# A change to a kernel

A Trainium2 kernel in raw Bass. Each change is traced through the code before it is run; then its result is given, and at the end why.

## The inputs

From the reference program:

~~~python
kernel_name = 'mk_adaln_ffn_d2_seqx_r4_42d1ac'
~~~

The reference program's inputs, by name, type and shape:

~~~text
x: float32 [16, 256, 256]
condB_zX: float32 [16]
condB_zY: float32 [16]
condB_zR: float32 [16]
itok_B_0_8: int32 [16]
L0_ffn_W_fc: float32 [1024, 256]
L0_ffn_b_fc: float32 [1024]
L0_ffn_A_fc: float32 [16, 256]
L0_ffn_B_fc: float32 [1024, 16]
L0_ffn_W_proj: float32 [256, 1024]
L0_ffn_b_proj: float32 [256]
L0_ffn_A_proj: float32 [16, 1024]
L0_ffn_B_proj: float32 [256, 16]
L1_cond_W1: float32 [10, 256, 64]
L1_cond_b1: float32 [10, 64]
L1_cond_W2: float32 [10, 64, 256]
L1_cond_b2: float32 [10, 256]
L1_cond_gamma: float32 [10, 256]
L1_cond_beta: float32 [10, 256]
L1_ffn_W_qkv: float32 [256, 768]
L1_ffn_b_qkv: float32 [768]
L1_ffn_W_gate: float32 [256, 8]
L1_ffn_b_gate: float32 [8]
L1_ffn_W_experts: float32 [8, 256, 256]
L1_ffn_b_experts: float32 [8, 256]
~~~

## The kernel

This version passes the check below. Parts that the changes do not touch are left out, as marked.

~~~python
from contextlib import ExitStack
import concourse.bass as bass
from concourse import mybir
ALU = mybir.AluOpType
ACT = mybir.ActivationFunctionType
AX = mybir.AxisListType
F32 = mybir.dt.float32
F32R = mybir.dt.float32r
BF16 = mybir.dt.bfloat16
I32 = mybir.dt.int32
P = 128
B, S, D = 16, 256, 256
F = 1024
H, HD = 16, 16
E = 8
# ... lines 16 to 18 left out
BT = 2
TOK = BT * S
STEPS = B // BT
NT = TOK // P
DC = D // P
FC = F // P
NH = BT * H
NG = NH // 4
VW = HD + 1
QMAX, QMIN = 127.0, -128.0
MAGIC = 1.5 * 2.0**23
LN_EPS = 1e-5
# ... lines 31 to 57 stand in the diff
    eng.wait_ge(sem, value)
def block_kernel(nc, a, out):
    scr = nc.dram_tensor("qk_parts", (2, 3, D, TOK), BF16, kind="Internal").ap()
    ctx = ExitStack()
    with ctx:
        top = [(nc.sbuf_base + 63) // 64 * 64]
        def sb(name, shape, dt=F32, at=None):
            n = 1
            for s in shape[1:]:
                n *= s
            n = (n * (2 if dt == BF16 else 4) + 63) // 64 * 64
            if at is None:
                at = top[0]
                top[0] += n
            t = nc.alloc_sbuf_tensor_at(name, shape, dt, offset=at)
            return t
# ... lines 74 to 77 left out
        def sem(name):
            return ctx.enter_context(nc.semaphore(name))
        ident = sb("ident", [P, P])
# ... lines 81 to 85 left out
        bex = sb("bex", [64, D], F32R)
        bias_cols = sb("bias_cols", [P, 12])
# ... lines 88 to 95 stand in the diff
        qk_parts = sb("qk_parts_sb", [P, 3, 4, TOK], BF16, at=h_at)
        qk_at = region(2 * H * TOK * 2)
        qs = sb("qs", [P, H, TOK], BF16, at=qk_at)
        ks = sb("ks", [P, H, TOK], BF16, at=qk_at + H * TOK * 2)
        act_h, act_l = sb("act_h", [P, DC, TOK], F32R), sb("act_l", [P, DC, TOK], F32R)
        x = sb("x", [P, NT, D + 2])
        u_at, d_at, t_at = region(4096), region(4096), region(4096)
        up = sb("up", [P, NT, D], at=u_at)
        wraw = sb("wraw", [P, 2, BT, D], at=u_at)
        y = sb("y", [P, NT, D], at=u_at)
        dn = sb("dn", [P, NT, D], at=d_at)
# ... lines 107 to 112 stand in the diff
        acc = sb("acc", [P, NT, D])
# ... lines 114 to 120 stand in the diff
        rden = sb("rden", [P, 2, 4, 1])
        nm = sb("nm", [P, 4, 2])
        bc = sb("bc", [P, BT, 3, D])
        w1_h, w1_l = sb("w1_h", [P, BT, DC, P], F32R), sb("w1_l", [P, BT, DC, P], F32R)
        w2_h, w2_l = sb("w2_h", [P, BT, D], F32R), sb("w2_l", [P, BT, D], F32R)
        b1c = sb("b1c", [P, BT])
        st = sb("st", [P, NT, 6])
        mv = sb("mv", [P, NT, 2])
        ve, rsd, rst = sb("ve", [P, NT]), sb("rsd", [P, NT]), sb("rst", [P, NT])
        lg, ge, gt, g2 = (sb(n, [P, NT, E]) for n in ("lg", "ge", "gt", "g2"))
        eq, s1, s2, cmb = (sb(n, [P, NT, E]) for n in ("eq", "s1", "s2", "cmb"))
# ... lines 132 to 144 left out
        b_fcn = sb("b_fcn", [P, FC, R], at=qk_at + 23616)
        b_pjn = sb("b_pjn", [P, DC, R], at=qk_at + 24128)
        bt_pj = sb("bt_pj", [R, D], at=qk_at + 24256)
        bias_rows = sb("bias_rows", [12, P], at=qk_at + 25600)
        bex_raw = sb("bex_raw", [64, D], at=qk_at + 26112)
# ... lines 150 to 160 stand in the diff
        bex_loaded = sem("bex_loaded")
        bex_zeroed = sem("bex_zeroed")
# ... lines 163 to 171 left out
        v_step = sem("v_step")
        p_step = sem("p_step")
# ... lines 174 to 179 stand in the diff
        h_ready = sem("h_ready")
        x1_ready = sem("x1_ready")
        xb2_ready = sem("xb2_ready")
        lang_loaded = sem("lang_loaded")
        lang_split = sem("lang_split")
# ... lines 185 to 191 stand in the diff
        parts_ready = sem("parts_ready")
        scr_written = sem("scr_written")
        qk_loaded = [sem(f"qk_loaded{b}") for b in range(BT)]
# ... lines 195 to 198 left out
        moe_added = sem("moe_added")
        gen_full = sem("gen_full")
        main_step = sem("main_step")
        att_step = sem("att_step")
        s_ready = sem("s_ready")
# ... lines 204 to 216 stand in the diff
        DONE = {}
        for c in range(DC):
            DONE[("CT", c)] = (at_ready, 3 * DC, c)
            DONE[("XT", c)] = (at_ready, 3 * DC, DC + c)
            DONE[("ZT", c)] = (at_ready, 3 * DC, 2 * DC + c)
        for f in range(FC):
            DONE[("FC", f)] = (g_ready, FC, f)
        for t in range(NT):
            DONE[("PJ", t)] = (x1_ready, NT, t)
# ... lines 226 to 234 stand in the diff
            eng.wait_ge(gen_full, k * NU + UNITS.index(unit) + 1)
# ... lines 236 to 243 stand in the diff
            sp.dma_start(wfc_n[:], a["L0_ffn_W_fc"].rearrange("(c p) d -> p c d", p=P)).then_inc(w_loaded, 16)
            sp.dma_start(a_fc[:], a["L0_ffn_A_fc"]).then_inc(lora_loaded, 16)
            sp.dma_start(b_fcn[:], a["L0_ffn_B_fc"].rearrange("(c p) r -> p c r", p=P)).then_inc(lora_loaded, 16)
            sp.dma_start(wpj_n[:], a["L0_ffn_W_proj"].rearrange("(c p) f -> p c f", p=P)).then_inc(w_loaded, 16)
            sp.dma_start(a_pj[:], a["L0_ffn_A_proj"]).then_inc(lora_loaded, 16)
            sp.dma_start(b_pjn[:], a["L0_ffn_B_proj"].rearrange("(c p) r -> p c r", p=P)).then_inc(lora_loaded, 16)
            sp.dma_start(bias_rows[0:8, :], a["L0_ffn_b_fc"].rearrange("(c p) -> c p", p=P)).then_inc(bias_loaded, 16)
            sp.dma_start(bias_rows[8:12, :], a["L1_ffn_b_qkv"][0:2 * D].rearrange("(c p) -> c p", p=P)).then_inc(bias_loaded, 16)
            for dst, src in ((bpj_bc[:], a["L0_ffn_b_proj"]), (bvg_bc[:, 0:D], a["L1_ffn_b_qkv"][2 * D:3 * D]),
                             (bvg_bc[:, D:D + E], a["L1_ffn_b_gate"])):
                sp.dma_start(dst, src.partition_broadcast(P)).then_inc(bias_loaded, 16)
            for i, n in enumerate(("condB_zX", "condB_zY", "condB_zR")):
                sp.dma_start(z_all[:, i, :], a[n].partition_broadcast(P)).then_inc(bias_loaded, 16)
            sp.dma_start(wqkv_n[:], a["L1_ffn_W_qkv"].rearrange("(c p) n -> p c n", p=P)).then_inc(rest_loaded, 16)
            sp.dma_start(wg_n[:], a["L1_ffn_W_gate"].rearrange("(c p) n -> p c n", p=P)).then_inc(rest_loaded, 16)
            for c in range(DC):
                sp.dma_start(wex_n[:, c], a["L1_ffn_W_experts"][:, c * P:(c + 1) * P, :].rearrange("e p f -> p e f"))\
                    .then_inc(rest_loaded, 16)
            sp.wait_ge(bex_zeroed, 1)
# ... lines 263 to 271 stand in the diff
                                         min_val=0, max_val=L - 1)
                    w1 = a["L1_cond_W1"][bass.ds(lang, 1)].rearrange("l (c p) a -> p (l c) a", p=P)
                    w2 = a["L1_cond_W2"][bass.ds(lang, 1)].rearrange("l a h -> (l a) h")
                    b1 = a["L1_cond_b1"][bass.ds(lang, 1)].rearrange("l a -> a l")
                    for half in range(2):
                        sp.dma_start(wraw[:, 0, b].rearrange("p (c m) -> p c m", c=DC)[:, :, half * A:(half + 1) * A], w1)\
                            .then_inc(lang_loaded, 16)
                        sp.dma_start(wraw[half * A:(half + 1) * A, 1, b], w2).then_inc(lang_loaded, 16)
                        with nc.allow_non_contiguous_dma(reason="one bias for each partition"):
                            sp.dma_start(b1c[half * A:(half + 1) * A, b:b + 1], b1).then_inc(lang_loaded, 16)
# ... lines 282 to 298 stand in the diff
                        for c in range(8):
                            sp.dma_start(dst[16 * c:16 * c + 16, :, b * S:(b + 1) * S],
# ... lines 301 to 313 stand in the diff
            nc.gpsimd.memset(bex_raw[:], 0.0).then_inc(bex_zeroed, 1)
            pool.wait_ge(p_step, 1)
            nc.gpsimd.affine_select(out=ident[:], in_=ident[:], compare_op=ALU.not_equal, fill=1.0, base=0,
# ... lines 317 to 319 left out
            nc.gpsimd.memset(val[:], 0.0).then_inc(p_step, 1)
            pool.wait_ge(p_step, 2)
            nc.gpsimd.memset(val[:, :, 0:H * VW].rearrange("p t (h w) -> p t h w", w=VW)[:, :, :, HD:VW], 1.0)
            nc.gpsimd.memset(cs[:].bitcast(F32), 0.0).then_inc(consts_made, 1)
            for i in range(2):
# ... lines 325 to 333 stand in the diff
                def link(ins):
                    n[0] += 1
                    ins.then_inc(p_step, 1)
                    pool.wait_ge(p_step, base + n[0])
                    settle(pool, "pool")
                wait(pool, x1_ready, k * NT)
# ... lines 340 to 344 left out
                wait(pool, at_ready, k * 3 * DC)
                settle(pool, "pool")
                for b in range(BT):
                    t0, t1 = 2 * b, 2 * b + 1
                    pool.dma_start(up[1:P, t0], xs[b, 0:P - 1]).then_inc(x_loaded, 16)
                    pool.dma_start(up[0:1, t0], xs[b, 1:2]).then_inc(x_loaded, 16)
                    pool.dma_start(up[:, t1], xs[b, P - 1:2 * P - 1]).then_inc(x_loaded, 16)
                    pool.dma_start(dn[:, t0], xs[b, 1:P + 1]).then_inc(x_loaded, 16)
                    pool.dma_start(dn[0:P - 1, t1], xs[b, P + 1:2 * P]).then_inc(x_loaded, 16)
                    pool.dma_start(dn[P - 1:P, t1], xs[b, 2 * P - 2:2 * P - 1]).then_inc(x_loaded, 16)
                nc.gpsimd.tensor_copy(z_cur[:], z_all[:, :, bass.ds(k * BT, BT)])
                pool.wait_ge(x_loaded, 16 * 14 * (k + 1))
                settle(pool, "pool")
# ... lines 358 to 392 stand in the diff
                main(k)
        @block.tensor
        def _(pe):
            def mm(o, l, r, start=True, stop=True):
                return pe.matmul(o, l, r, start=start, stop=stop)
# ... lines 398 to 404 left out
            def bank():
                wait(pe, setup_ev, job[0] - 7)
# ... lines 407 to 417 left out
            pe.wait_ge(bias_loaded, 16 * 8)
            o = bank()
            pe.transpose(o[:, 0:12], bias_rows[:], ident[0:12, 0:12]).then_inc(setup_pe, 1)
# ... lines 421 to 440 left out
            for f2 in range(FC // 2):
                o = bank()
                for i in range(2):
                    f = 2 * f2 + i
                    for c in range(DC):
                        ins = pe.transpose(o[:, i * D + c * P:i * D + (c + 1) * P],
                                           tq1[:, c * F + f * P:c * F + (f + 1) * P], ident[:])
                ins.then_inc(setup_pe, 1)
            pe.wait_ge(setup_ev, job[0])
            pe.wait_ge(wts_ready, 1)
# ... lines 451 to 466 stand in the diff
                    else:
                        pe.wait_ge(z_ready, (k + 1) * NT)
                        src = y
                    for t in range(NT):
                        ins = pe.transpose(o[:, t * P:(t + 1) * P], src[:, t, i * P:(i + 1) * P], ident[:])
                elif kind == "FC":
                    pe.wait_ge(at_ready, k * 3 * DC + DC)
# ... lines 474 to 476 left out
                elif kind == "PJ":
                    pe.wait_ge(h_ready, (k + 1) * FC)
# ... lines 479 to 482 left out
                elif kind == "A1":
                    pe.wait_ge(at_ready, k * 3 * DC + 2 * DC)
# ... lines 485 to 490 left out
                elif kind == "A2":
# ... lines 492 to 494 left out
                    ins = mm(o[:, 0:D], rs[:, tok], w2_l[:, i // 2], False, True)
                elif kind == "V":
                    pe.wait_ge(at_ready, (k + 1) * 3 * DC)
                    tok = slice(i * P, (i + 1) * P)
                    for c in range(DC):
# ... lines 500 to 505 stand in the diff
                elif kind == "CB":
                    pe.wait_ge(comb_ready, k + 1)
                    settle(pe, "pe")
                    for t in range(NT):
                        ins = pe.transpose(o[0:64, t * P:(t + 1) * P], cs[:, t].bitcast(F32), ident[:])
# ... lines 511 to 521 left out
            def scores(j, n):
# ... lines 523 to 536 stand in the diff
                                           prob[:, n % 2, qt, kt * P:(kt + 1) * P], ident[:])
                ins.then_inc(pt_full, 1)
# ... lines 539 to 575 stand in the diff
        def _(act):
            def hi(dst, src):
                nc.scalar.activation(dst, src, ACT.Copy).then_inc(hi_ready, 1)
# ... lines 579 to 583 left out
            for c in range(DC):
                for half in range(2):
                    act.wait_ge(setup_pe, 12 + 2 * c + half + 1)
                    hi(wfc_h[:, c, half * 512:(half + 1) * 512], banks[(12 + 2 * c + half) % 8][:])
            for f2 in range(FC // 2):
                act.wait_ge(setup_pe, 16 + f2 + 1)
                hi(wpj_h[:, 2 * f2:2 * f2 + 2], banks[(16 + f2) % 8][:].rearrange("p (f o) -> p f o", f=2))
# ... lines 591 to 597 stand in the diff
                    full(act, k, u)
                    wait(act, h_ready, k * FC + i - 1)
                    signal(nc.scalar.activation(gel[:, i % 2], psum(u)[:], ACT.Gelu, bias=bias_cols[:, i:i + 1]), u)
                elif kind == "A1":
                    full(act, k, u)
                    act.wait_ge(lang_loaded, 16 * 18 * (k + 1))
                    for b in range(BT):
                        tok = slice(b * S, (b + 1) * S)
                        ins = nc.scalar.activation(r1[:, tok], psum(u)[:, tok], ACT.Relu, bias=b1c[:, b:b + 1])
                    signal(ins, u)
# ... lines 608 to 615 stand in the diff
                elif kind == "CB":
                    full(act, k, u)
                    signal(nc.scalar.activation(cbt[:], psum(u)[0:64, :], ACT.Copy), u)
            def exps(j, n):
# ... lines 620 to 642 stand in the diff
        def _(dve):
            n0 = [0]
            def link0(ins):
                n0[0] += 1
                ins.then_inc(v_step, 1)
                dve.wait_ge(v_step, n0[0])
            for half in range(2):
                dve.wait_ge(setup_pe, half + 1)
                nc.vector.tensor_copy(bt_fc[:, half * 512:(half + 1) * 512], banks[half][0:R, :]).then_inc(setup_ev, 1)
            dve.wait_ge(setup_pe, 3)
            nc.vector.tensor_copy(bt_pj[:], banks[2][0:R, 0:D]).then_inc(setup_ev, 1)
            dve.wait_ge(setup_pe, 4)
# ... lines 655 to 660 stand in the diff
                                        apply_absolute_value=True).then_inc(amax_part, 1)
            def quantized(i, w, low_rank):
                dve.wait_ge(amax_all, i + 1)
                m = amax[:, 2 + i:3 + i]
                link0(nc.vector.tensor_scalar(m, m, 1.0 / QMAX, None, ALU.mult))
# ... lines 666 to 673 left out
                for jb in range(4):
                    b = 4 + 4 * i + jb
                    dve.wait_ge(setup_pe, b + 1)
                    dst = (tq2 if i == 0 else tq1)
                    ins = nc.vector.scalar_tensor_tensor(dst[:, jb * 512:(jb + 1) * 512], banks[b % 8][:], 2.0,
# ... lines 679 to 682 left out
            dve.sem_inc(eff_ready, 1)
            quantized(1, wpj_n, 1)
            dve.sem_inc(eff_ready, 1)
# ... lines 686 to 689 left out
            for jb in range(8):
                dve.wait_ge(hi_ready, 4 + jb + 1)
                o = banks[(12 + jb) % 8]
                if jb < 4:
                    c, half = divmod(jb, 2)
                    w = slice(half * 512, (half + 1) * 512)
                    ins = nc.vector.tensor_tensor(wfc_l[:, c, w], o[:], wfc_h[:, c, w].bitcast(F32), ALU.subtract)
                else:
                    f = 2 * (jb - 4)
                    ins = nc.vector.tensor_tensor(wpj_l[:, f:f + 2], o[:].rearrange("p (f o) -> p f o", f=2),
                                                  wpj_h[:, f:f + 2].bitcast(F32), ALU.subtract)
                ins.then_inc(setup_ev, 1)
            nc.vector.tensor_tensor(wex_l[:], wex_n[:], wex_h[:].bitcast(F32), ALU.subtract)
            dve.wait_ge(bex_loaded, 64)
            link0(nc.vector.tensor_copy(bex[:], bex_raw[:]))
            nc.vector.tensor_tensor(bex[32:64], bex_raw[32:64], bex[32:64].bitcast(F32), ALU.subtract)\
# ... lines 706 to 715 stand in the diff
                ins.then_inc(main_step, 1)
# ... lines 717 to 724 stand in the diff
                    dve.wait_ge(g_ready, k * FC + i + 1)
                    link(k, nc.vector.tensor_copy(hid_h[:, i], gel[:, i % 2]))
                    nc.vector.tensor_tensor(hid_l[:, i], gel[:, i % 2], hid_h[:, i].bitcast(F32), ALU.subtract)\
                        .then_inc(h_ready, 1)
                elif kind == "PJ":
# ... lines 730 to 732 left out
                elif kind == "A1":
                    dve.wait_ge(r1_ready, k + 1)
                    link(k, nc.vector.tensor_copy(rs[:], r1[:]))
                    nc.vector.tensor_tensor(rs[A:P], r1[A:P], rs[A:P].bitcast(F32), ALU.subtract).then_inc(rs_ready, 1)
# ... lines 737 to 744 left out
                elif kind == "V":
                    full(dve, k, u)
                    nc.vector.tensor_tensor(val[:, i, 0:H * VW].rearrange("p (h w) -> p h w", w=VW)[:, :, 0:HD],
                                            o[:, 0:D].rearrange("p (h d) -> p h d", d=HD),
                                            bvg_bc[:, 0:D].rearrange("p (h d) -> p h d", d=HD), ALU.add)
# ... lines 750 to 776 stand in the diff
                return v.unsqueeze(2).to_broadcast([P, NT, E])
            def gate_shift(k):
                dve.wait_ge(v_ready, (k + 1) * NT)
                link(k, nc.vector.tensor_reduce(gm[:], lg[:], AX.X, ALU.max))
                nc.vector.tensor_tensor(lg[:], lg[:], wide(gm[:]), ALU.subtract).then_inc(lg_ready, 1)
            def gate_top2(k):
                dve.wait_ge(ge_ready, k + 1)
                link(k, nc.vector.tensor_reduce(gm[:], ge[:], AX.X, ALU.add))
                link(k, nc.vector.reciprocal(gm[:], gm[:]))
                link(k, nc.vector.tensor_tensor(gt[:], ge[:], wide(gm[:]), ALU.mult))
                for g, s in ((gt, s1), (g2, s2)):
                    link(k, nc.vector.tensor_reduce(gm[:], g[:], AX.X, ALU.max))
                    link(k, nc.vector.tensor_tensor(eq[:], g[:], wide(gm[:]), ALU.is_equal))
                    link(k, nc.vector.tensor_tensor(eq[:], eq[:], rank_row[:].unsqueeze(1).to_broadcast([P, NT, E]),
                                                    ALU.mult))
                    link(k, nc.vector.tensor_reduce(gm[:], eq[:], AX.X, ALU.max))
                    link(k, nc.vector.tensor_tensor(s[:], eq[:], wide(gm[:]), ALU.is_equal))
                    if g is gt:
                        link(k, nc.vector.scalar_tensor_tensor(g2[:], s1[:], -2.0, gt[:], ALU.mult, ALU.add))
                link(k, nc.vector.tensor_tensor(s1[:], s1[:], s2[:], ALU.add))
                link(k, nc.vector.tensor_tensor(cmb[:], s1[:], gt[:], ALU.mult))
                nc.vector.tensor_copy(cs[:, :, 0:E], cmb[:])
                link(k, nc.vector.tensor_copy(cs[:, :, 32:32 + E], cmb[:]))
                nc.vector.tensor_tensor(cs[:, :, E:2 * E], cmb[:], cs[:, :, 0:E].bitcast(F32), ALU.subtract)
                nc.vector.tensor_tensor(cs[:, :, 32 + E:32 + 2 * E], cmb[:], cs[:, :, 0:E].bitcast(F32), ALU.subtract)\
                    .then_inc(comb_ready, 1)
            def split_languages(k):
                dve.wait_ge(lang_loaded, 16 * 18 * (k + 1))
                w1 = wraw[:, 0].rearrange("p b (c m) -> p b c m", c=DC)
                nc.vector.tensor_copy(w1_h[:], w1)
                link(k, nc.vector.tensor_copy(w2_h[:], wraw[:, 1]))
                nc.vector.tensor_tensor(w1_l[:], w1, w1_h[:].bitcast(F32), ALU.subtract)
                nc.vector.tensor_tensor(w2_l[:], wraw[:, 1], w2_h[:].bitcast(F32), ALU.subtract).then_inc(lang_split, 1)
            def normalize(k):
                link(k, nc.vector.tensor_scalar(ve[:], mv[:, :, 1], LN_EPS, None, ALU.add))
                link(k, nc.vector.tensor_scalar(rsd[:].bitcast(I32), ve[:].bitcast(I32), -0.5, RSQRT_SEED,
                                                ALU.mult, ALU.add))
                for _ in range(4):
                    link(k, nc.vector.scalar_tensor_tensor(rst[:], rsd[:], -0.5, rsd[:], ALU.mult, ALU.mult))
# ... lines 816 to 830 stand in the diff
                s[0] += 1
                ins.then_inc(att_step, 1)
                dve.wait_ge(att_step, j * A_STEP + s[0])
# ... lines 834 to 875 stand in the diff
        "L0_ffn_B_fc", "L0_ffn_W_proj", "L0_ffn_b_proj", "L0_ffn_A_proj", "L0_ffn_B_proj", "L1_cond_W1",
# ... lines 877 to 891 left out
~~~

## The check

Each version is built for the chip and then run in the instruction-level simulator with its race detector on. The run must end, and the outputs must be finite and agree with the reference within bounds. A version can fail by a data race, a semaphore race, a deadlock, NaN or inf, wrong values, a read of memory that it has not written, or a refusal by the build. The simulator fills memory that was never written with NaN and refuses most reads of bytes that still belong to an earlier tile.

## Change 1, to the kernel above

~~~diff
--- before.py
+++ after.py
@@ -31,27 +31,40 @@
 RSQRT_SEED = 1597463007.0
 Q_PART = (0, 0, 1, 1, 0, 2, 1, 2)
 K_PART = (0, 1, 0, 1, 2, 0, 2, 1)
-FFN_UNITS = [("CT", c) for c in range(DC)] + [("FC", f) for f in range(FC)]
-MID_UNITS = (
-    [("PJ", t) for t in range(NT)]
+FREE_WORK = [("W", 0), ("ST", 0), ("SPLIT", 0), ("LN", 0)]
+SLOTTED = (
+    [("W", 0), ("ST", 0)]
+    + [("CT", c) for c in range(DC)]
+    + [("FC", f) for f in range(FC)]
+    + [("PJ", t) for t in range(NT)]
     + [("XT", c) for c in range(DC)]
-    + [("A1", 0)]
+    + [("SPLIT", 0), ("A1", 0)]
     + [("A2", t) for t in range(NT)]
+    + [("LN", 0)]
     + [("ZT", c) for c in range(DC)]
+    + [("QK", m) for m in range(4)]
+    + [("V", t) for t in range(NT)]
 )
-END_UNITS = [("V", t) for t in range(NT)] + [("QK", m) for m in range(4)] + [("CB", 0)]
-for _t in range(NT):
-    END_UNITS += [("MB", _t)] + [("ME", 4 * _t + q) for q in range(4)]
-UNITS = FFN_UNITS + MID_UNITS + END_UNITS
+EXPERTS = [("ME", 0), ("ME", 1), ("ME", 2), ("CB", 0), ("ME", 3), ("MB", 0)]
+for _t in range(1, NT):
+    EXPERTS += [("ME", 4 * _t + q) for q in range(4)] + [("MB", _t)]
+UNITS = [u for u in SLOTTED + EXPERTS if u not in FREE_WORK]
 NU = len(UNITS)
-SLOT = {("CT", 0): 1, ("CT", 1): 1, ("PJ", 0): 5, ("PJ", 1): 8, ("PJ", 2): 11, ("PJ", 3): 14,
-        ("XT", 0): 17, ("XT", 1): 17, ("A1", 0): 19, ("A2", 0): 21, ("A2", 1): 21, ("A2", 2): 22,
-        ("A2", 3): 22, ("ZT", 0): 28, ("ZT", 1): 28}
-for _f in range(FC):
-    SLOT[("FC", _f)] = 3
-SPLIT_SLOT = 4
-LN_SLOT = 23
-NSLOT = NH + 3
+FIRST_SLOT = {"W": [0], "ST": [3], "CT": [4, 4], "FC": [6] * 8, "PJ": [8, 10, 12, 14], "XT": [15, 15],
+              "SPLIT": [15], "A1": [17], "A2": [18, 18, 19, 19], "LN": [19], "ZT": [24, 24],
+              "QK": [26, 28, 30, 32], "V": [35, 35, 36, 36]}
+SLOT = {(kind, i): n for kind, at in FIRST_SLOT.items() for i, n in enumerate(at)}
+NSLOT = NH + 5
+BANK = {}
+for _i, _u in enumerate(u for u in UNITS if u not in EXPERTS):
+    BANK[_u] = 6 + _i % 2
+for _i, _u in enumerate(EXPERTS):
+    BANK[_u] = (0, 1, 6, 7)[_i % 4]
+def before(u):
+    at = UNITS.index(u)
+    for i in range(at - 1, at - NU - 1, -1):
+        if BANK[UNITS[i]] == BANK[u]:
+            return UNITS[i], i < 0
 def wait(eng, sem, value):
     if isinstance(value, int) and value <= 0:
         return
@@ -88,8 +101,8 @@
         bpj_bc = sb("bpj_bc", [P, D])
         bvg_bc = sb("bvg_bc", [P, D + E])
         rank_row = sb("rank_row", [P, E])
-        z_all = sb("z_all", [P, 3, B])
-        z_cur = sb("z_cur", [P, 3, BT])
+        z_all = sb("z_all", [P, 4, B])
+        z_cur = sb("z_cur", [P, 4, BT])
         h_at = region(2 * FC * TOK * 4)
         hid_h = sb("hid_h", [P, FC, TOK], F32R, at=h_at)
         hid_l = sb("hid_l", [P, FC, TOK], F32R, at=h_at + FC * TOK * 4)
@@ -107,6 +120,7 @@
         xb2 = sb("xb2", [P, NT, D], at=d_at)
         lap = sb("lap", [P, NT, D], at=t_at)
         gel = sb("gel", [P, 2, TOK], at=t_at)
+        qf = sb("qf", [P, 2, TOK], at=t_at)
         r1 = sb("r1", [P, TOK], at=t_at)
         rs = sb("rs", [P, TOK], F32R, at=t_at + TOK * 4)
         x1 = sb("x1", [P, NT, D])
@@ -114,7 +128,6 @@
         val = sb("val", [P, NT, H * VW + 16])
         p_at, pts_at = region(4096), region(4096)
         prob = sb("prob", [P, 2, 2, S], at=p_at)
-        qf = sb("qf", [P, 2, TOK], at=p_at)
         pts = sb("pts", [P, 2, 2, S], at=pts_at)
         ovs = sb("ovs", [P, S])
         tmp = sb("tmp", [P, 2, 4, HD])
@@ -150,11 +163,11 @@
         bt_fc = sb("bt_fc", [R, F], at=p_at)
         a_pj = sb("a_pj", [R, F], at=pts_at)
         banks = [ctx.enter_context(nc.psum_tensor(f"bank{i}", [P, 512], F32)) for i in range(8)]
-        sc = banks[0:3]
-        pt = banks[3:5]
-        ov = banks[5]
-        gen = banks[6:8]
+        sc = banks[0:2]
+        pt = banks[2:4]
+        ov = banks[4:6]
         w_loaded = sem("w_loaded")
+        z_made = sem("z_made")
         lora_loaded = sem("lora_loaded")
         rest_loaded = sem("rest_loaded")
         bias_loaded = sem("bias_loaded")
@@ -174,6 +187,9 @@
         x_loaded = sem("x_loaded")
         c_ready = sem("c_ready")
         xb_ready = sem("xb_ready")
+        sums_ready = sem("sums_ready")
+        w_ready = sem("w_ready")
+        wx_ready = sem("wx_ready")
         ah_ready = sem("ah_ready")
         at_ready = sem("at_ready")
         g_ready = sem("g_ready")
@@ -185,7 +201,6 @@
         r1_ready = sem("r1_ready")
         rs_ready = sem("rs_ready")
         y_ready = sem("y_ready")
-        zn_ready = sem("zn_ready")
         z_ready = sem("z_ready")
         v_ready = sem("v_ready")
         qf_ready = sem("qf_ready")
@@ -204,13 +219,13 @@
         nm_ready = sem("nm_ready")
         p_ready = sem("p_ready")
         pt_full = sem("pt_full")
-        pts_ready = [sem(f"pts_ready{i}") for i in range(2)]
+        pts_ready = sem("pts_ready")
         pv_done = sem("pv_done")
         ovs_ready = sem("ovs_ready")
         ot_ready = sem("ot_ready")
         ot_used = sem("ot_used")
         att_added = sem("att_added")
-        stored = sem("stored")
+        stored = [sem(f"stored{b}") for b in range(BT)]
         settled = {n: sem(f"settled_{n}") for n in ("sp", "pool", "pe", "dve")}
         def settle(eng, name):
             eng.sem_inc(settled[name], 1)
@@ -226,9 +241,9 @@
             DONE[("A2", t)] = (y_ready, NT, t)
             DONE[("V", t)] = (v_ready, NT, t)
             DONE[("QK", t)] = (qf_ready, 4, t)
-            DONE[("MB", t)] = (moe_added, 5 * NT, 5 * t)
             for q in range(4):
-                DONE[("ME", 4 * t + q)] = (moe_added, 5 * NT, 5 * t + q + 1)
+                DONE[("ME", 4 * t + q)] = (moe_added, 5 * NT, 5 * t + q)
+            DONE[("MB", t)] = (moe_added, 5 * NT, 5 * t + 4)
         DONE[("A1", 0)] = (r1_ready, 1, 0)
         DONE[("CB", 0)] = (combt_ready, 1, 0)
         def full(eng, k, unit):
@@ -236,8 +251,8 @@
         def signal(ins, unit):
             ins.then_inc(DONE[unit][0], 1)
         def psum(unit):
-            return gen[UNITS.index(unit) % 2]
-        P_CREDIT, PT_CREDIT, PV_CREDIT = 3, 2, 2
+            return banks[BANK[unit]]
+        P_CREDIT, PT_CREDIT, PTS_CREDIT, PV_CREDIT, OT_CREDIT = 2, 2, 2, 2, 2
         block = ctx.enter_context(nc.Block())
         @block.sync
         def _(sp):
@@ -263,9 +278,7 @@
             for r in (0, 8, 32, 40):
                 sp.dma_start(bex_raw[r:r + E, :], a["L1_ffn_b_experts"]).then_inc(bex_loaded, 16)
             def languages(k):
-                sp.wait_ge(c_ready, k + 1)
-                settle(sp, "sp")
-                wait(sp, z_ready, k * NT)
+                sp.wait_ge(at_ready, k * 3 * DC + DC)
                 settle(sp, "sp")
                 for b in range(BT):
                     lang = sp.value_load(a["itok_B_0_8"].rearrange("(o n) -> o n", o=1)[:, bass.ds(k * BT + b, 1)],
@@ -282,17 +295,17 @@
                     for i, n in enumerate(("L1_cond_b2", "L1_cond_gamma", "L1_cond_beta")):
                         sp.dma_start(bc[:, b, i], a[n][bass.ds(lang, 1)].rearrange("l h -> (l h)").partition_broadcast(P))\
                             .then_inc(lang_loaded, 16)
-            def stores(j):
-                for b in range(BT):
-                    sp.wait_ge(att_added, j * NG + (b + 1) * NG // BT)
-                    settle(sp, "sp")
-                    sp.dma_start(out[bass.ds(j * BT + b, 1)].rearrange("b (t p) d -> p (b t) d", p=P),
-                                 acc[:, 2 * b:2 * b + 2]).then_inc(stored, 16)
-            def stack(k):
+            def store(j, b):
+                sp.wait_ge(att_added, j * NG + (b + 1) * NG // BT)
+                settle(sp, "sp")
+                sp.dma_start(out[bass.ds(j * BT + b, 1)].rearrange("b (t p) d -> p (b t) d", p=P),
+                             acc[:, 2 * b:2 * b + 2]).then_inc(stored[b], 16)
+            def write_parts(k):
                 for m in range(4):
                     sp.wait_ge(parts_ready, 4 * k + m + 1)
                     sp.dma_start(scr[m // 2, :, (m % 2) * P:(m % 2 + 1) * P, :].rearrange("s p t -> p s t"),
                                  qk_parts[:, :, m, :]).then_inc(scr_written, 16)
+            def read_parts(k):
                 sp.wait_ge(scr_written, 64 * (k + 1))
                 for b in range(BT):
                     for i, (dst, part) in enumerate(((qs, Q_PART), (ks, K_PART))):
@@ -301,13 +314,18 @@
                                          scr[i, part[c], :, b * S:(b + 1) * S].rearrange("(h d) t -> d h t", d=HD))\
                                 .then_inc(qk_loaded[b], 16)
             languages(0)
-            stack(0)
+            write_parts(0)
+            read_parts(0)
             with sp.Fori(1, STEPS) as k:
                 languages(k)
-                stores(k - 1)
-                stack(k)
-            stores(STEPS - 1)
-            sp.wait_ge(stored, 16 * BT * STEPS)
+                store(k - 1, 0)
+                write_parts(k)
+                store(k - 1, 1)
+                read_parts(k)
+            store(STEPS - 1, 0)
+            store(STEPS - 1, 1)
+            for b in range(BT):
+                sp.wait_ge(stored[b], 16 * STEPS)
         @block.gpsimd
         def _(pool):
             nc.gpsimd.memset(ident[:], 0.0).then_inc(p_step, 1)
@@ -325,9 +343,9 @@
                 pool.wait_ge(amax_part, i + 1)
                 nc.gpsimd.partition_all_reduce(amax[:, 2 + i:3 + i], amax[:, i:i + 1], P,
                                                bass.bass_isa.ReduceOp.max).then_inc(amax_all, 1)
-            pool.wait_ge(bias_loaded, 16 * 8)
+            pool.wait_ge(z_made, 1)
             xi = x[:, :, 1:D + 1]
-            N_STEP = 14
+            N_STEP = 1
             def main(k):
                 base = 2 + k * N_STEP
                 n = [0]
@@ -358,35 +376,16 @@
                 nc.gpsimd.tensor_copy(x[:, :, 0:1], x[:, :, 2:3])
                 link(nc.gpsimd.tensor_copy(x[:, :, D + 1:D + 2], x[:, :, D - 1:D]))
                 nc.gpsimd.tensor_tensor(dn[:], up[:], dn[:], ALU.add)
-                link(nc.gpsimd.tensor_tensor(lap[:], x[:, :, 0:D], x[:, :, 2:D + 2], ALU.add))
-                link(nc.gpsimd.tensor_scalar(up[:], xi, -2.0, None, ALU.mult))
-                nc.gpsimd.tensor_tensor(dn[:], dn[:], up[:], ALU.add)
-                link(nc.gpsimd.tensor_tensor(lap[:], lap[:], up[:], ALU.add))
-                for b in range(BT):
-                    ts = slice(2 * b, 2 * b + 2)
-                    nc.gpsimd.tensor_scalar(dn[:, ts], dn[:, ts], z_cur[:, 1, b:b + 1], None, ALU.mult)
-                    ins = nc.gpsimd.tensor_scalar(lap[:, ts], lap[:, ts], z_cur[:, 0, b:b + 1], None, ALU.mult)
-                link(ins)
-                link(nc.gpsimd.tensor_tensor(lap[:], lap[:], dn[:], ALU.add))
-                link(nc.gpsimd.tensor_scalar(dn[:], xi, -1.0, 1.0, ALU.mult, ALU.add))
-                link(nc.gpsimd.tensor_tensor(dn[:], dn[:], xi, ALU.mult))
-                for b in range(BT):
-                    ts = slice(2 * b, 2 * b + 2)
-                    ins = nc.gpsimd.tensor_scalar(dn[:, ts], dn[:, ts], z_cur[:, 2, b:b + 1], None, ALU.mult)
-                link(ins)
-                nc.gpsimd.tensor_tensor(dn[:], lap[:], dn[:], ALU.add).then_inc(c_ready, 1)
+                wait(pool, parts_ready, k * 4)
+                nc.gpsimd.tensor_tensor(lap[:], x[:, :, 0:D], x[:, :, 2:D + 2], ALU.add).then_inc(sums_ready, 1)
+                pool.wait_ge(w_ready, k + 1)
+                nc.gpsimd.tensor_tensor(up[:], up[:], xi, ALU.mult).then_inc(wx_ready, 1)
                 nc.gpsimd.tensor_tensor(xi, xi, bpj_bc[:].unsqueeze(1).to_broadcast([P, NT, D]), ALU.add)\
                     .then_inc(xb_ready, 1)
                 pool.wait_ge(lang_loaded, 16 * 18 * (k + 1))
                 for t in range(NT):
                     pool.wait_ge(x1_ready, k * NT + t + 1)
                     nc.gpsimd.tensor_tensor(xb2[:, t], x1[:, t], bc[:, t // 2, 0], ALU.add).then_inc(xb2_ready, 1)
-                for t in range(NT):
-                    pool.wait_ge(zn_ready, k * NT + t + 1)
-                    link(nc.gpsimd.tensor_tensor(y[:, t], y[:, t], bc[:, t // 2, 1], ALU.mult))
-                    nc.gpsimd.tensor_tensor(y[:, t], y[:, t], bc[:, t // 2, 2], ALU.add).then_inc(z_ready, 1)
-                while n[0] < N_STEP:
-                    link(nc.gpsimd.tensor_copy(z_cur[:, 0, 0:1], z_cur[:, 0, 0:1]))
                 assert n[0] == N_STEP, n[0]
             main(0)
             with pool.Fori(1, STEPS) as k:
@@ -451,16 +450,17 @@
             pe.sem_inc(pt_full, PT_CREDIT)
             pe.sem_inc(pv_done, PV_CREDIT)
             def unit(k, u):
+                if u in FREE_WORK:
+                    return
                 kind, i = u
-                at = UNITS.index(u)
-                prev = UNITS[at - 2]
-                s, n, place = DONE[prev]
-                wait(pe, s, (k if at >= 2 else k - 1) * n + place + 1)
+                prev, earlier = before(u)
+                done, n, place = DONE[prev]
+                wait(pe, done, (k - 1 if earlier else k) * n + place + 1)
                 o = psum(u)
                 if kind in ("CT", "XT", "ZT"):
                     if kind == "CT":
                         pe.wait_ge(c_ready, k + 1)
-                        src = dn
+                        src = up
                     elif kind == "XT":
                         pe.wait_ge(x1_ready, (k + 1) * NT)
                         src = x1
@@ -500,6 +500,7 @@
                         ins = mm3(o[:, 0:D + E], act_h[:, c, tok], act_l[:, c, tok], wvg_h[:, c], wvg_l[:, c],
                                   c == 0, c == DC - 1)
                 elif kind == "QK":
+                    pe.wait_ge(at_ready, (k + 1) * 3 * DC)
                     w = slice(i * P, (i + 1) * P)
                     for c in range(DC):
                         ins = mm3(o[:], wqk_h[:, c, w], wqk_l[:, c, w], act_h[:, c], act_l[:, c], c == 0, c == DC - 1)
@@ -523,14 +524,16 @@
                 b, h = divmod(n, H)
                 if h == 0:
                     pe.wait_ge(qk_loaded[b], 256 * (j + 1))
-                pe.wait_ge(p_ready, j * NH + n + 1 - 3 + P_CREDIT)
+                if n == 0:
+                    pe.wait_ge(moe_added, 5 * NT * (j + 1))
+                pe.wait_ge(p_ready, j * NH + n - 1 + P_CREDIT)
                 for qt in range(2):
                     q0 = b * S + qt * P
-                    ins = mm(sc[n % 3][:, qt * S:(qt + 1) * S], qs[:, h, q0:q0 + P], ks[:, h, b * S:(b + 1) * S])
+                    ins = mm(sc[n % 2][:, qt * S:(qt + 1) * S], qs[:, h, q0:q0 + P], ks[:, h, b * S:(b + 1) * S])
                 ins.then_inc(s_ready, 1)
             def turn(j, n):
                 pe.wait_ge(p_ready, j * NH + n + 1 + P_CREDIT)
-                pe.wait_ge(pts_ready[n % 2], j * NH // 2 + n // 2 + 1)
+                pe.wait_ge(pts_ready, j * NH + n - 1 + PTS_CREDIT)
                 for kt in range(2):
                     for qt in range(2):
                         ins = pe.transpose(pt[n % 2][:, kt * S + qt * P:kt * S + (qt + 1) * P],
@@ -539,37 +542,37 @@
             def values(j, n):
                 b, h = divmod(n, H)
                 g, q = divmod(n, 4)
-                pe.wait_ge(pts_ready[n % 2], j * NH // 2 + n // 2 + 2)
+                pe.wait_ge(pts_ready, j * NH + n + 1 + PTS_CREDIT)
                 if q == 0:
-                    pe.wait_ge(ot_used, j * NG + g + 1)
+                    pe.wait_ge(ot_used, j * NG + g - 1 + OT_CREDIT)
                 for kt in range(2):
-                    ins = mm(ov[32 * q:32 * q + 32, 0:S], val[:, 2 * b + kt, h * VW:h * VW + 32],
+                    ins = mm(ov[g % 2][32 * q:32 * q + 32, 0:S], val[:, 2 * b + kt, h * VW:h * VW + 32],
                              pts[:, n % 2, kt], kt == 0, kt == 1)
                 ins.then_inc(pv_done, 1)
             def turn_back(j, g):
                 pe.wait_ge(ovs_ready, j * NG + g + 1)
                 for qt in range(2):
-                    ins = pe.transpose(ov[:, S + qt * P:S + (qt + 1) * P], ovs[:, qt * P:(qt + 1) * P], ident[:])
+                    ins = pe.transpose(ov[g % 2][:, S + qt * P:S + (qt + 1) * P], ovs[:, qt * P:(qt + 1) * P], ident[:])
                 ins.then_inc(ot_ready, 1)
             def slots(k, j):
                 for n in range(NSLOT):
                     if n < NH:
                         scores(j, n)
+                    if 2 <= n < NH + 2:
+                        turn(j, n - 2)
+                    if 3 <= n < NH + 3:
+                        values(j, n - 3)
+                    if n >= 7 and n % 4 == 3:
+                        turn_back(j, (n - 7) // 4)
                     if k is not None:
-                        for u in FFN_UNITS + MID_UNITS:
+                        for u in SLOTTED:
                             if SLOT[u] == n:
                                 unit(k, u)
-                    if n >= 6 and (n - 3) % 4 == 3:
-                        turn_back(j, (n - 3) // 4)
-                    if 1 <= n <= NH:
-                        turn(j, n - 1)
-                    if 2 <= n <= NH + 1:
-                        values(j, n - 2)
-            for u in UNITS:
+            for u in SLOTTED + EXPERTS:
                 unit(0, u)
             with pe.Fori(1, STEPS) as k:
                 slots(k, k - 1)
-                for u in END_UNITS:
+                for u in EXPERTS:
                     unit(k, u)
             slots(None, STEPS - 1)
         @block.scalar
@@ -591,7 +594,13 @@
             act.sem_inc(p_ready, P_CREDIT)
             def unit(k, u):
                 kind, i = u
-                if kind in ("CT", "XT", "ZT"):
+                if kind == "W":
+                    act.wait_ge(sums_ready, k + 1)
+                    for b in range(BT):
+                        ins = nc.scalar.activation(up[:, 2 * b:2 * b + 2], x[:, 2 * b:2 * b + 2, 1:D + 1], ACT.Identity,
+                                                   scale=z_cur[:, 2, b:b + 1], bias=z_cur[:, 3, b:b + 1])
+                    ins.then_inc(w_ready, 1)
+                elif kind in ("CT", "XT", "ZT"):
                     full(act, k, u)
                     nc.scalar.activation(act_h[:, i], psum(u)[:], ACT.Copy).then_inc(ah_ready, 1)
                 elif kind == "FC":
@@ -608,8 +617,10 @@
                 elif kind == "QK":
                     full(act, k, u)
                     wait(act, parts_ready, 4 * k + i - 1)
-                    signal(nc.scalar.activation(qf[:, i % 2], psum(u)[:], ACT.Identity, bias=bias_cols[:, 8 + i:9 + i],
-                                                scale=0.25 if i < 2 else 1.0), u)
+                    for dst in (qk_parts[:, 0, i], qf[:, i % 2]):
+                        ins = nc.scalar.activation(dst, psum(u)[:], ACT.Identity, bias=bias_cols[:, 8 + i:9 + i],
+                                                   scale=0.25 if i < 2 else 1.0)
+                    signal(ins, u)
                 elif u == ("V", NT - 1):
                     act.wait_ge(lg_ready, k + 1)
                     nc.scalar.activation(ge[:], lg[:], ACT.Exp).then_inc(ge_ready, 1)
@@ -620,23 +631,31 @@
                 act.wait_ge(nm_ready, j * NH + n + 1)
                 act.wait_ge(pt_full, j * NH + n - 1 + PT_CREDIT)
                 for qt in range(2):
-                    ins = nc.scalar.activation(prob[:, n % 2, qt], sc[n % 3][:, qt * S:(qt + 1) * S], ACT.Exp,
+                    ins = nc.scalar.activation(prob[:, n % 2, qt], sc[n % 2][:, qt * S:(qt + 1) * S], ACT.Exp,
                                                bias=nm[:, n % 4, qt:qt + 1])
                 ins.then_inc(p_ready, 1)
+            def copy_turned(j, n):
+                act.wait_ge(pt_full, j * NH + n + 1 + PT_CREDIT)
+                act.wait_ge(pv_done, j * NH + n - 1 + PV_CREDIT)
+                nc.scalar.activation(pts[:, n % 2].rearrange("p a b -> p (a b)"), pt[n % 2][:], ACT.Copy)\
+                    .then_inc(pts_ready, 1)
             def slots(k, j):
                 for n in range(NSLOT):
+                    if 2 <= n < NH + 2:
+                        copy_turned(j, n - 2)
                     if n < NH:
                         exps(j, n)
                     if k is not None:
-                        for u in FFN_UNITS + MID_UNITS:
+                        for u in SLOTTED:
                             if SLOT[u] == n:
                                 unit(k, u)
             act.wait_ge(wts_ready, 1)
-            for u in UNITS:
+            act.sem_inc(pts_ready, PTS_CREDIT)
+            for u in SLOTTED + EXPERTS:
                 unit(0, u)
             with act.Fori(1, STEPS) as k:
                 slots(k, k - 1)
-                for u in END_UNITS:
+                for u in EXPERTS:
                     unit(k, u)
             slots(None, STEPS - 1)
         @block.vector
@@ -655,6 +674,9 @@
             nc.vector.tensor_copy(bias_cols[:], banks[3][:, 0:12]).then_inc(setup_ev, 1)
             dve.wait_ge(setup_ev, 4)
             link0(nc.vector.tensor_scalar(bias_cols[:, 8:10], bias_cols[:, 8:10], 0.25, None, ALU.mult))
+            link0(nc.vector.tensor_tensor(z_all[:, 3], z_all[:, 0], z_all[:, 1], ALU.add))
+            link0(nc.vector.scalar_tensor_tensor(z_all[:, 3], z_all[:, 3], -2.0, z_all[:, 2], ALU.mult, ALU.add))
+            nc.vector.tensor_scalar(z_all[:, 2], z_all[:, 2], -1.0, None, ALU.mult).then_inc(z_made, 1)
             dve.wait_ge(w_loaded, 32)
             for i, w in enumerate((wfc_n, wpj_n)):
                 nc.vector.tensor_reduce(amax[:, i:i + 1], w[:].rearrange("p c d -> p (c d)"), AX.X, ALU.max,
@@ -706,10 +728,8 @@
                 .then_inc(wts_ready, 1)
             dve.wait_ge(wts_ready, 1)
             dve.wait_ge(consts_made, 1)
-            for i in range(2):
-                dve.sem_inc(pts_ready[i], 1)
-            dve.sem_inc(ot_used, 1)
-            M_STEP = 78
+            dve.sem_inc(ot_used, OT_CREDIT)
+            M_STEP = 76
             m = [0]
             def link(k, ins):
                 m[0] += 1
@@ -717,8 +737,22 @@
                 dve.wait_ge(main_step, k * M_STEP + m[0])
             def unit(k, u):
                 kind, i = u
-                o = psum(u)
-                if kind in ("CT", "XT", "ZT"):
+                o = None if u in FREE_WORK else psum(u)
+                if kind == "ST":
+                    dve.wait_ge(wx_ready, k + 1)
+                    for c, src in enumerate((lap, dn)):
+                        for b in range(BT):
+                            ts = slice(2 * b, 2 * b + 2)
+                            ins = nc.vector.scalar_tensor_tensor(up[:, ts], src[:, ts], z_cur[:, c, b:b + 1], up[:, ts],
+                                                                 ALU.mult, ALU.add)
+                        if c == 0:
+                            link(k, ins)
+                    ins.then_inc(c_ready, 1)
+                elif kind == "SPLIT":
+                    split_languages(k)
+                elif kind == "LN":
+                    normalize(k)
+                elif kind in ("CT", "XT", "ZT"):
                     dve.wait_ge(ah_ready, DONE[u][1] * k + DONE[u][2] + 1)
                     signal(nc.vector.tensor_tensor(act_l[:, i], o[:], act_h[:, i].bitcast(F32), ALU.subtract), u)
                 elif kind == "FC":
@@ -750,27 +784,27 @@
                     signal(nc.vector.tensor_tensor(lg[:, i], o[:, D:D + E], bvg_bc[:, D:D + E], ALU.add), u)
                     if i == NT - 1:
                         gate_shift(k)
+                        gate_top2(k)
                 elif kind == "QK":
                     dve.wait_ge(qf_ready, 4 * k + i + 1)
                     q = qf[:, i % 2]
-                    link(k, nc.vector.tensor_copy(qk_parts[:, 0, i], q))
                     link(k, nc.vector.tensor_tensor(q, q, qk_parts[:, 0, i], ALU.subtract))
                     link(k, nc.vector.tensor_copy(qk_parts[:, 1, i], q))
                     nc.vector.tensor_tensor(qk_parts[:, 2, i], q, qk_parts[:, 1, i], ALU.subtract)\
                         .then_inc(parts_ready, 1)
-                    if i == 0:
-                        gate_top2(k)
                 elif kind == "MB":
                     full(dve, k, u)
-                    if i == 0:
-                        wait(dve, stored, 16 * BT * k)
-                    signal(nc.vector.tensor_tensor(acc[:, i], o[:, 0:D], x1[:, i], ALU.add), u)
+                    dve.wait_ge(moe_added, DONE[u][1] * k + DONE[u][2])
+                    signal(nc.vector.tensor_tensor(acc[:, i], o[:, 0:D], acc[:, i], ALU.add), u)
                 elif kind == "ME":
                     full(dve, k, u)
                     t, q = divmod(i, 4)
-                    dve.wait_ge(moe_added, DONE[u][1] * k + DONE[u][2])
-                    link(k, nc.vector.scalar_tensor_tensor(acc[:, t], o[:, 0:D], cmb[:, t, 2 * q:2 * q + 1], acc[:, t],
-                                                           ALU.mult, ALU.add))
+                    if q == 0 and t % 2 == 0:
+                        wait(dve, stored[t // 2], 16 * k)
+                    if q > 0:
+                        dve.wait_ge(moe_added, DONE[u][1] * k + DONE[u][2])
+                    link(k, nc.vector.scalar_tensor_tensor(acc[:, t], o[:, 0:D], cmb[:, t, 2 * q:2 * q + 1],
+                                                           x1[:, t] if q == 0 else acc[:, t], ALU.mult, ALU.add))
                     signal(nc.vector.scalar_tensor_tensor(acc[:, t], o[:, D:2 * D], cmb[:, t, 2 * q + 1:2 * q + 2],
                                                           acc[:, t], ALU.mult, ALU.add), u)
             def wide(v):
@@ -816,15 +850,15 @@
                     link(k, nc.vector.tensor_tensor(rst[:], rst[:], ve[:], ALU.mult))
                     link(k, nc.vector.scalar_tensor_tensor(rsd[:], rst[:], 1.5, rsd[:], ALU.add, ALU.mult))
                 for t in range(NT):
-                    nc.vector.tensor_scalar(y[:, t], y[:, t], mv[:, t, 0:1], rsd[:, t:t + 1], ALU.subtract, ALU.mult)\
-                        .then_inc(zn_ready, 1)
+                    ins = nc.vector.scalar_tensor_tensor(y[:, t], y[:, t], mv[:, t, 0:1], bc[:, t // 2, 1],
+                                                         ALU.subtract, ALU.mult)
+                link(k, ins)
+                for t in range(NT):
+                    nc.vector.scalar_tensor_tensor(y[:, t], y[:, t], rsd[:, t:t + 1], bc[:, t // 2, 2],
+                                                   ALU.mult, ALU.add).then_inc(z_ready, 1)
             def main_units(k, us):
                 for u in us:
                     unit(k, u)
-                    if u == ("FC", FC - 1):
-                        split_languages(k)
-                    if u == ("A2", NT - 1):
-                        normalize(k)
             A_STEP = NG
             s = [0]
             def alink(j, ins):
@@ -834,42 +868,36 @@
             def slots(k, j):
                 s[0] = 0
                 for n in range(NSLOT):
-                    g = (n - 3) // 4
-                    back = n >= 6 and (n - 3) % 4 == 3
-                    if back:
+                    if n >= 7 and n % 4 == 3:
+                        g = (n - 7) // 4
                         dve.wait_ge(pv_done, j * NH + 4 * g + 4 + PV_CREDIT)
-                        nc.vector.tensor_copy(ovs[:], ov[:, 0:S]).then_inc(ovs_ready, 1)
+                        nc.vector.tensor_copy(ovs[:], ov[g % 2][:, 0:S]).then_inc(ovs_ready, 1)
                     if n < NH:
                         dve.wait_ge(s_ready, j * NH + n + 1)
-                        nc.vector.tensor_reduce(nm[:, n % 4], sc[n % 3][:].rearrange("p (q k) -> p q k", q=2), AX.X,
+                        nc.vector.tensor_reduce(nm[:, n % 4], sc[n % 2][:].rearrange("p (q k) -> p q k", q=2), AX.X,
                                                 ALU.max, negate=True).then_inc(nm_ready, 1)
-                    if k is not None:
-                        main_units(k, [u for u in FFN_UNITS + MID_UNITS if SLOT[u] == n])
-                    if back:
+                    if n >= 8 and n % 4 == 0:
+                        g = (n - 8) // 4
                         b, gb = divmod(g, NG // BT)
                         dve.wait_ge(ot_ready, j * NG + g + 1)
-                        o = ov[:, S:2 * S].rearrange("p (q h w) -> p q h w", q=2, h=4)
+                        o = ov[g % 2][:, S:2 * S].rearrange("p (q h w) -> p q h w", q=2, h=4)
                         alink(j, nc.vector.reciprocal(rden[:], o[:, :, :, HD:VW]))
                         nc.vector.tensor_tensor(tmp[:], o[:, :, :, 0:HD], rden[:].to_broadcast([P, 2, 4, HD]),
                                                 ALU.mult).then_inc(ot_used, 1)
-                        dve.wait_ge(ot_used, j * NG + g + 2)
+                        dve.wait_ge(ot_used, j * NG + g + 1 + OT_CREDIT)
                         dst = acc[:, 2 * b:2 * b + 2, gb * 4 * HD:(gb + 1) * 4 * HD]
                         nc.vector.tensor_tensor(dst, dst, tmp[:].rearrange("p q h w -> p q (h w)"), ALU.add)\
                             .then_inc(att_added, 1)
-                    if 1 <= n <= NH:
-                        i = n - 1
-                        dve.wait_ge(pt_full, j * NH + i + 1 + PT_CREDIT)
-                        dve.wait_ge(pv_done, j * NH + i - 1 + PV_CREDIT)
-                        nc.vector.tensor_copy(pts[:, i % 2].rearrange("p a b -> p (a b)"), pt[i % 2][:])\
-                            .then_inc(pts_ready[i % 2], 1)
+                    if k is not None:
+                        main_units(k, [u for u in SLOTTED if SLOT[u] == n])
             def done():
-                assert m[0] == M_STEP, m[0]
+                assert m[0] == M_STEP, f"{m[0]} steps"
                 m[0] = 0
-            main_units(0, UNITS)
+            main_units(0, SLOTTED + EXPERTS)
             done()
             with dve.Fori(1, STEPS) as k:
                 slots(k, k - 1)
-                main_units(k, END_UNITS)
+                main_units(k, EXPERTS)
                 done()
             slots(None, STEPS - 1)
 _INS = ["x", "condB_zX", "condB_zY", "condB_zR", "itok_B_0_8", "L0_ffn_W_fc", "L0_ffn_b_fc", "L0_ffn_A_fc",
~~~

### Trace

1. Hunks in order.
- Unit tables: `SLOTTED`, `EXPERTS`, `SLOT`, `BANK`, `before`; NSLOT 35 to 37.
- `z_all` and `z_cur` gain a row; `qf` moves from `p_at` to `t_at`.
- Banks: sc 0-1, pt 2-3, ov 4-5; units on 6-7, experts on 0, 1, 6, 7.
- Semaphores: new `z_made`, `sums_ready`, `w_ready`, `wx_ready`; `zn_ready` gone; `pts_ready` single, `stored` per batch.
- `DONE` for ME and MB is renumbered.
- SP: `languages` waits on `at_ready`; store, write and read are interleaved.
- Pool: stencil shortened, N_STEP 1; LN affine leaves Pool.
- PE: bank waits, slot order, credits.
- ACT: W, part 0 of QK, `copy_turned`.
- DVE: z row 3, ST, SPLIT, LN, gate order, ME first; M_STEP 76.

2. Bank order. The non-expert units number 2+8+4+2+1+4+2+4+4 = 31, so V3 (index 30) is in bank 6 and V2 in 7. The 20 experts end with ME15 in bank 6 and MB3 in bank 7. `before(CT0)` wraps to ME15, place 18; at k=0 the value is -20+19, skipped. CT1 wraps to MB3, value 0, skipped. ME2 waits for V3, CB for V2, ME3 for ME0, MB0 for ME1. Emission follows nondecreasing slots in list order, so `k * NU + UNITS.index(unit) + 1` matches issue order.

3. Do banks 0 and 1 collide between scores and experts? PE reaches ME0(k) after `turn(j, 31)` at slot 33, which waits `p_ready` for head 31. ACT's exp waited `nm_ready`, so the DVE read is done too. In the other direction, `scores(j, 0)` waits `moe_added, 5 * NT * (j + 1)`: four MEs and one MB per t make 20. That line closes both.

4. Attention pipeline, middle slot n=11. scores(11) needs exps 9. turn(9) needs exps 9 and copy 7. ACT's `copy_turned(9)` needs turn 9 and values 7 (PE slot 10). values(8) needs copy 8 (ACT slot 10), and as q=0, g=2, needs `ot_used` at 8j+3, that is, group 0, finished by DVE at slot 8. turn_back(1) needs DVE's `ovs` copy at slot 11, which needs values 7 (slot 10). DVE reads ov at slot 12 after `ot_ready`. No cycle appears. First trips use credits of 2. At the end, values 31 is at slot 34, turn_back 7 at 35, the add of group 7 at 36, the last of 37 slots.

5. Reuse in that pipeline. `exps(n)` waits for turn n-2 before overwriting prob; copy n waits for values n-2 before overwriting pts. `nm` slot n-4 is free because scores n waited exps n-2. ovs for g+1 is written after DVE waited `ot_ready` for g. ov[g%2] is rewritten only after `ot_used` of g-2, whose multiply follows the reciprocal on DVE.

6. `qf` now shares 4096 bytes with lap, gel, r1 and rs. ACT's QK write follows `full`, so PE has passed A2's reads of rs; QK also waits all of `at_ready`. Next, lap(k) could overwrite qf(k-1): Pool's `wait(pool, parts_ready, k * 4)` covers the last DVE subtraction reading it. gel(k) over lap(k): ST reads lap before `c_ready`, then CT, then FC. All these aliases hold.

7. Stencil. `z_all[:, 3]` becomes zR-2(zX+zY), then row 2 is negated and `z_made` rises; the DVE had waited setup_pe 4, behind PE's `bias_loaded, 16 * 8`, which covers all 2+3+3 transfers. ACT writes up = -zR·x + row 3; Pool multiplies by x; ST adds lap·zX, then dn·zY. This equals the old algebra. ACT overwrites up only after `sums_ready`, set by the Pool instruction after the one reading up; per-core order on partition-aligned operands covers that read. ST's two passes are joined by `link`. xi is changed after `w_ready`. The per-partition scale and bias on ACT are legal operands.

8. Step counts. QK loses four links, ST and LN add one each: 78-4+2 = 76. Pool's old printed links come to 13 with padding to 14; one printed link remains, for N_STEP 1. Lines 340-344 are left out, so a link there cannot be excluded by sight, though they stand before the x loads finish.

9. `languages(k)` writes wraw over up and y, and refills bc and b1c. `at_ready >= 6k+2` means CT(k) transposes of up are complete, hence ST and Pool's reads are too. The k-1 readers of bc (Pool's xb2, DVE's LN) precede ZT(k-1). DVE's y(k) follows SPLIT's reads. Is the supply in time? SPLIT sits at slot 15 and SP needs only CT at slot 4 before it issues the loads, ahead of store(k-1, 0). No hang results.

10. QK moved to slots 26-32, while scores still read qs and ks. `read_parts(k)` requires all four writes, hence `parts_ready` of QK3, whose matmul follows scores 31 on PE. Scr rewriting at QK0 (slot 26) follows PE's `qk_loaded[1]` wait at head 16. hid(k) is written from slot 6, after s_ready of heads fed by `read_parts`, which waited `scr_written`; thus qk_parts(k-1) had been read. ACT's part 0 lands over hid after PJ's matmuls, and `signal` sits on the second activation of the in-order engine.

11. V at slots 35-36 rewrites val after values 31 at slot 34, with `full` proving PE order. values(j) sees V(j) through the `moe_added` wait. Gates: `gate_top2` follows ACT's exp at slot 36, before ME needs cmb; CB waits `comb_ready`. MB's combt wait is in lines left out.

12. acc. ME with q=0 overwrites acc from x1 after `stored[t // 2]` at t=0 and t=2, each covering two tiles. Later MEs wait `5t+q` and MB `5t+4`, matching increment order. Store 0 waits group 3 (slot 20), store 1 group 7 (slot 36); DVE reaches ME only after issuing both. `read_parts` waits behind store 1, but nobody needs it until the next scores. No cycle.

13. LN: (y-mean)·gamma for four tiles, one `link` on the last, then ·rsd+beta with `z_ready` each, four per trip. PE waits `(k + 1) * NT`. The factors commute, so values agree. `bc` was awaited in SPLIT.

14. Semaphores: each changed one has one incrementing engine or fully counted DMAs. `lang_loaded` for k+1 starts only after CT(k+1), past all three waiters of k. Space grows by about 64 bytes a partition.

15. Weighing: no fault emerged. The riskiest new access is QK's qf in the `t_at` region, closed by `wait(pool, parts_ready, k * 4)`; next the expert use of score banks, closed by the `moe_added` wait. The forecast is a pass, with the remaining doubt in the lines left out.

Verdict before the run: it passes the check (chance of passing: 87 in 100).

### Result

The version passed the check.

## Why change 1 passed

A near version failed with a semaphore race:

~~~text
SemaphoreRace: DVE (I-4408) waits for semaphore $160 stored >= 16, which can be met by SP (I-370) (incremented it to 16) and also by SP (I-399) (incremented it to 32): on hardware the wait may pass after either.
~~~

From that version to this one:

~~~diff
--- before.py
+++ after.py
@@ -226,5 +226,5 @@
         ot_used = sem("ot_used")
         att_added = sem("att_added")
-        stored = sem("stored")
+        stored = [sem(f"stored{b}") for b in range(BT)]
         settled = {n: sem(f"settled_{n}") for n in ("sp", "pool", "pe", "dve")}
         def settle(eng, name):
@@ -300,5 +300,5 @@
                 settle(sp, "sp")
                 sp.dma_start(out[bass.ds(j * BT + b, 1)].rearrange("b (t p) d -> p (b t) d", p=P),
-                             acc[:, 2 * b:2 * b + 2]).then_inc(stored, 16)
+                             acc[:, 2 * b:2 * b + 2]).then_inc(stored[b], 16)
             def write_parts(k):
                 for m in range(4):
@@ -325,5 +325,6 @@
             store(STEPS - 1, 0)
             store(STEPS - 1, 1)
-            sp.wait_ge(stored, 16 * BT * STEPS)
+            for b in range(BT):
+                sp.wait_ge(stored[b], 16 * STEPS)
         @block.gpsimd
         def _(pool):
@@ -800,5 +801,5 @@
                     t, q = divmod(i, 4)
                     if q == 0 and t % 2 == 0:
-                        wait(dve, stored, 16 * (BT * (k - 1) + t // 2 + 1))
+                        wait(dve, stored[t // 2], 16 * k)
                     if q > 0:
                         dve.wait_ge(moe_added, DONE[u][1] * k + DONE[u][2])
~~~

It could most easily have broken at the guard on `acc`, which DVE's first expert of tiles 0 and 2 overwrites from `x1` while SP's stores may still be reading it. In the near version both stores of a trip raised one semaphore. At k=1, t=0 DVE's wait was for 16, and the message says that either SP (I-370, to 16) or SP (I-399, to 32) can meet it.

The rule comes from the message and from the Trainium skill's DMA page: two DMAs in flight on one semaphore can jointly reach a threshold before the first has landed, so where a wait takes an intermediate count, the page gives each in-flight buffer its own.

Here `.then_inc(stored[b], 16)` with `wait(dve, stored[t // 2], 16 * k)` gives each half of `acc` its own count. Reuse across trips is ordered too. `store(k, b)` waits for `att_added` of pass k. DVE makes those additions in the next trip, or in the final `slots`, after its `ME` units of trip k waited `stored[b] >= 16 * k`. So at most one store per semaphore is outstanding when its count is awaited; at k=0 the wait is skipped because no store has been issued. SP's final loop then waits `16 * STEPS` on each.

On a chip. No chip run of this version is shown, and a pass in the simulator leaves that open.

The trace in hindsight. The forecast was right. Step 12 decided it with `stored[t // 2]`, but neither it nor step 14's "fully counted DMAs" says why one store per semaphore is in flight.

Step 2 is false in places. "the 20 experts" are 21, CB included. "ME15 in bank 6 and MB3 in bank 7": ME14 is in 6, ME15 in 7, MB3 in 0. "`before(CT0)` wraps to ME15, place 18": it wraps to ME14, place 17, and the k=0 value is -2. "CT1 wraps to MB3, value 0": it wraps to ME15, value -1. Both waits are still skipped, so the conclusion stands.

Steps 8 and 11 rested on left-out lines. The pass settles Pool's step count through its assert, and gives no simulator failure from MB's unseen wait.

To carry over. When a change interleaves DMAs that raise one semaphore, check whether a wait for an intermediate count can be met by another DMA still in flight; with one semaphore per buffer, also check that the next DMA on it is ordered after the wait for the previous count, or after the increments which that wait counted.
